# A change to a kernel

A Trainium2 kernel in raw Bass. Each change is traced through the code before it is run; then its result is given, and at the end why.

## The inputs

From the reference program:

~~~python
kernel_name = 'mk_xattn_ffn_d2_seqx_r4_af35d9'
~~~

The reference program's inputs, by name, type and shape:

~~~text
x: float32 [1, 2048, 256]
ctx_1024: float32 [1, 1601, 256]
mask_Bx1x1xS2_ff1: float32 [1, 1, 1, 1601]
mask_BxS2_bf0: bool [1, 1601]
L0_xattn_wq: float32 [256, 256]
L0_xattn_bq: float32 [256]
L0_xattn_wk: float32 [256, 256]
L0_xattn_bk: float32 [256]
L0_xattn_wv: float32 [256, 256]
L0_xattn_bv: float32 [256]
L0_xattn_wo: float32 [256, 256]
L0_xattn_bo: float32 [256]
L0_ffn_g_shared: float32 [256]
L0_ffn_W1_s: float32 [2, 256, 1024]
L0_ffn_b1_s: float32 [2, 1024]
L0_ffn_W2_s: float32 [2, 1024, 256]
L0_ffn_b2_s: float32 [2, 256]
L0_ffn_g_routed: float32 [256]
L0_ffn_W1_r: float32 [8, 256, 1024]
L0_ffn_b1_r: float32 [8, 1024]
L0_ffn_W2_r: float32 [8, 1024, 256]
L0_ffn_b2_r: float32 [8, 256]
L0_ffn_centroids: float32 [256, 8]
L1_xattn_Wq: float32 [256, 256]
L1_xattn_bq: float32 [256]
L1_xattn_Wk: float32 [256, 256]
L1_xattn_bk: float32 [256]
L1_xattn_Wv: float32 [256, 256]
L1_xattn_bv: float32 [256]
L1_xattn_Wo: float32 [256, 256]
L1_xattn_bo: float32 [256]
L1_ffn_theta: float32 [256, 256]
L1_ffn_phi: float32 [256, 256]
L1_ffn_theta_noise: float32 [256, 256]
L1_ffn_phi_noise: float32 [256, 256]
~~~

## The kernel

This version passes the check below. Parts that the changes do not touch are left out, as marked.

~~~python
import concourse.bass as bass
from concourse import mybir
from contextlib import ExitStack
F32 = mybir.dt.float32
BF16 = mybir.dt.bfloat16
F16 = mybir.dt.float16
F32R = mybir.dt.float32r
U8 = mybir.dt.uint8
ALU = mybir.AluOpType
ACT = mybir.ActivationFunctionType
AX = mybir.AxisListType
P = 128
S = 2048
KV = 1601
D = 256
DH = D // P
# ... lines 17 to 21 left out
CH = 512
NC = S // CH
TPC = CH // P
GROUP = 32
QH = P // GROUP
NQ = H // QH
UNITS = NC * NQ
PARTS = 2
PRODUCTS = ((0, 0), (0, 1), (1, 0))
HALF = P // 2
BLOCK_HEADS = P // HD
E_S, E_R = 2, 8
NE = E_S + E_R
HID = 1024
HT = HID // P
KCH = [(n, min(CH, KV - n)) for n in range(0, KV, CH)]
BCH = [(n, CH) for n in range(0, KV - CH, CH)] + [(KV - 66, 66)]
K_STACK = [0, 0, 1]
Q_STACK = [0, 1, 0]
SHIFT_ROW = HD * len(K_STACK)
MASK_ROW = SHIFT_ROW + PARTS
STACK = MASK_ROW + PARTS
WSCALE = 64.0
SAFE_SCORE = 68.0
LAMBDA = 3.0
# ... lines 47 to 52 stand in the diff
CUTS = NE * 4 * 2
CUTS_PER_UNIT = CUTS // UNITS
C_RING = 3
T = 256
MAX_STEPS = 2 * S // T + E_R - 1
SLOTS = (MAX_STEPS + 2) * T
FILLS = 10
WARM = 24
LN_EPS = 1e-5
RMS_EPS = float(2.0 ** -23)
ROUND = 1.5 * 2.0 ** 23
PAIRS = 2 * KT
S_RING = 3
P_RING = 3
Q_RING = 5
GATHERS = 2 * TPC
WAVE_AT = (2, 3, 5, 6, 8, 9)
TWO_PI = 6.283185307179586
class Core:
    pass
def m_of(t):
    return KLAST if t == KT - 1 else P
def side_pieces(layer):
    order = []
    for c in range(NC + 1):
        done, ahead = c >= 1, c + 1 < NC
        turns = [("turn", c + 1, 0), ("turn", c + 1, 1)] if ahead else []
        outs = [("out", c - 1, 0), ("out", c - 1, 1)] if done else []
        asked = [("query", c + 1, 0), ("query", c + 1, 1)] if ahead else []
        back = [("xturn", c - 1, 0), ("xturn", c - 1, 1)] if done else []
        if layer == 0:
            order += outs + turns + asked[:1] + back + asked[1:] + ([("logit", c - 1, 0)] if done else [])
        else:
            order += turns + outs if c >= 1 else outs + turns
            order += asked + back + ([("wave", c - 1, i) for i in range(TPC)] if done else [])
    return {name: n for n, name in enumerate(order)}
def attention(nc, g, layer):
    w = g.attn[layer]
    first = layer == 0
    at = side_pieces(layer)
    with ExitStack() as es:
        sb = lambda name, shape, dt: es.enter_context(nc.sbuf_tensor(f"{name}_{layer}", shape, dt))
        ps = lambda name, shape: es.enter_context(nc.psum_tensor(f"{name}_{layer}", shape, F32))
        sem = lambda name: nc.alloc_semaphore(name=f"{name}_{layer}")
        kst = sb("kst", [P, H // 2, KV + 1], F32)
        v = sb("v", [P, KT, NQ, QH, GROUP], F32)
        prob = sb("prob", [P, P_RING, QH, CH], F32)
        late_base = nc.sbuf_base
        late = sb("late", [P, 14 * CH], F32)
        xn = sb("xn", [P, TPC, D], F32)
        xpT = sb("xpT", [P, PARTS, DH, CH], F16)
        qparts = sb("qparts", [P, DH, PARTS, CH], F32R)
        scratch_base = nc.sbuf_base
        scratch = sb("scratch", [P, CH], F32)
        amat = nc.alloc_sbuf_tensor_at(f"amat_{layer}", [P, DH, P], F32R, offset=scratch_base)
        maskparts = nc.alloc_sbuf_tensor_at(f"maskparts_{layer}", [KT, PARTS, P], F32R, offset=scratch_base + DH * P * 4)
        wqp = sb("wqp", [P, PARTS, DH, D], F16)
        wo = sb("wo", [P, DH, D], F32)
        bo = sb("bo", [P, D], F32)
        bvp = sb("bvp", [P, DH], F32)
        bqk = sb("bqk", [P, 2, DH], F32)
        stats = sb("stats", [P, TPC, 6], F32)
        mv = sb("mv", [P, TPC, 2], F32)
        rstd = sb("rstd", [P, TPC], F32)
        ostats = sb("ostats", [P, TPC, 6], F32)
        omv = sb("omv", [P, TPC, 2], F32)
        ovar, orstd, orms, opow, oscale, ogrow, oshift = (
            sb(n, [P, TPC], F32) for n in ("ovar", "orstd", "orms", "opow", "oscale", "ogrow", "oshift"))
        maskt = sb("maskt", [KT, P], F32)
        masku8 = sb("masku8", [KT, P], U8)
        sizes = sb("sizes", [P, 4], F32)
# ... lines 124 to 139 left out
        wq = flat_prob[:, KT * D + 9 * D:KT * D + 11 * D].rearrange("p (c n) -> p c n", c=DH)
        if not first:
            wk, wv, wq = (g.pre[:, n:n + 2 * D].rearrange("p (c n) -> p c n", c=DH) for n in (0, 2 * D, 9 * D))
            bqrow = g.pre[0:1, 7 * D:9 * D].rearrange("p (b n) -> p b n", b=2)
        slow_kst = flat_prob[:, 0:KV + 1]
        slow_qst = flat_prob[:, KV + 1:KV + 1 + CH]
        M_LOADS = len(K_STACK)
        M_QLOADS = len(Q_STACK) + 1
        Q_LOADS = 2 * len(Q_STACK) + 2
        Q_FIRST = [QH * len(Q_STACK), *[2 * len(Q_STACK)] * (NQ - 1)]
        kparts = nc.alloc_sbuf_tensor_at(f"kparts_{layer}", [P, DH, PARTS, KV + 1], F32R, offset=late_base)
        zrow = late[0:2 * PARTS * H, 13 * CH:14 * CH]
        hpk = late[:, 0:2 * CH].rearrange("p (i s) -> p i s", i=2)
        osum = late[:, 2 * CH:3 * CH]
        spread = late[:, 3 * CH:4 * CH]
        square = [osum, spread]
        on = late[:, 4 * CH:6 * CH].rearrange("p (i d) -> p i d", d=D)
        if first:
            piece = [late[:, 6 * CH:7 * CH], late[:, 7 * CH:8 * CH], more[:, 0:CH]]
            halves = [h.bitcast(F16).rearrange("p (a n) -> p a n", a=2)
                      for h in (late[:, 8 * CH:9 * CH], late[:, 9 * CH:10 * CH], more[:, CH:2 * CH])]
            xhl = late[:, 10 * CH:12 * CH].bitcast(F16).rearrange("p (a h s) -> p a h s", a=2, h=DH)
            xrows = late[:, 12 * CH:14 * CH].bitcast(F16).rearrange("p (t a d) -> p t a d", t=TPC, a=2)
            zeros = late[:, 10 * CH:11 * CH]
        else:
            power = late[:, 6 * CH:14 * CH].rearrange("p (t d) -> p t d", d=D)
            back0 = qparts[:].bitcast(F32).rearrange("p o r (n d) -> p (o r n) d", d=D)
            back = g.ctxT[:].rearrange("p h k -> p (h k)")[:, 0:GATHERS * D].rearrange("p (n d) -> p n d", d=D)
        banks = ps("banks", [P, 2 * S_RING + 2, CH])
        score = [banks[:, 2 * i:2 * i + 2, :] for i in range(S_RING)]
        outp = [banks[:, 2 * S_RING + i, :] for i in range(2)]
        turn = [score[0][:, 0, :], score[0][:, 1, :]]
        pj = [score[1][:, 0, :], score[1][:, 1, :], score[2][:, 0, :]]
        nrm = score[2][:, 1, :]
        slow_score = [banks[:, 4 * i:4 * i + 4, :].rearrange("p b s -> p (b s)") for i in range(2)]
        tailbank = [score[0][:, 0, :], score[0][:, 1, :], score[1][:, 0, :], score[1][:, 1, :]]
        x_loaded = [sem(f"x_loaded{c}") for c in range(NC)]
        wq_loaded, wk_loaded, wv_loaded, wo_loaded = (sem(n) for n in ("wq_loaded", "wk_loaded", "wv_loaded", "wo_loaded"))
        ctx_loaded = [sem(f"ctx_loaded{n}") for n in range(len(KCH))]
        mask_loaded, zero_ready = sem("mask_loaded"), sem("zero_ready")
        prepared, sel_ready, v_cleared, mask_step, maskt_ready, heads_ready = (
            sem(n) for n in ("prepared", "sel_ready", "v_cleared", "mask_step", "maskt_ready", "heads_ready"))
        mask_stored, shift_stored, b_loaded, q_stored = (sem(n) for n in ("mask_stored", "shift_stored", "b_loaded", "q_stored"))
        kmask_loaded, shifts_loaded, m_shifted = sem("kmask_loaded"), sem("shifts_loaded"), sem("m_shifted")
        k_loaded = [sem(f"k_loaded{q}") for q in range(NQ)]
        q_loaded = [sem(f"q_loaded{b}") for b in range(Q_RING)]
        turned, untangled, projected, high_ready, k_split = (
            sem(n) for n in ("turned", "untangled", "projected", "high_ready", "k_split"))
        brow_ready, a_done, a_ready, product_ready, normed, sized = (
            sem(n) for n in ("brow_ready", "a_done", "a_ready", "product_ready", "normed", "sized"))
        widest_ready, flag_step, v_projected, v_ready = (
            sem(n) for n in ("widest_ready", "flag_step", "v_projected", "v_ready"))
        stat_step, var_ready, rstd_ready, xn_ready, q_split = (
            sem(n) for n in ("stat_step", "var_ready", "rstd_ready", "xn_ready", "q_split"))
        scores_done, exp_done, pv_done = sem("scores_done"), sem("exp_done"), sem("pv_done")
        bv_loaded, bo_loaded = sem("bv_loaded"), sem("bo_loaded")
        out_read, chain_step, hpk_done = sem("out_read"), sem("chain_step"), sem("hpk_done")
        side_done, side_free = sem("side_done"), sem("side_free")
# ... lines 198 to 202 left out
        if first:
            early_hidden, early_gelu, early_split = (sem(n) for n in ("early_hidden", "early_gelu", "early_split"))
# ... lines 205 to 219 left out
        m_gathered, m_mask, m_loaded, m_scored, m_topped, m_part, m_parts, m_stored, m_weight, m_step, m_kstored, m_qloaded = (
            sem(f"m_{n}") for n in ("gathered", "mask", "loaded", "scored", "topped", "part", "parts", "stored", "weight", "step", "kstored", "qloaded"))
        block = es.enter_context(nc.Block())
# ... lines 223 to 226 left out
        job = {name: n for n, name in enumerate(jobs)}
        highs = [j for j in jobs if j[0] != "y"]
        high = {name: n for n, name in enumerate(highs)}
# ... lines 230 to 235 left out
        def stack_rows(dram, part, quad, k0, k1):
            o, half = quad // 2, quad % 2
            rows = dram[part, o * P:(o + 1) * P, k0:k1]
# ... lines 239 to 243 left out
        def side_bank(name, c, i):
            u = unit_of(name, c, i)
            return outp[(u + 1) % 2] if u < UNITS else tailbank[at[name, c, i] % len(tailbank)]
# ... lines 247 to 251 left out
        def sides_before(u):
            return sum(unit_of(*name) < u for name in at)
# ... lines 254 to 274 left out
        def _(sp):
# ... lines 276 to 278 left out
            def store_queries(c, parts):
                for o in parts:
                    sp.wait_ge(side_free, at["query", c, o] + 1)
                    sp.dma_start(g.q_dram[:, o * P:(o + 1) * P, c * CH:(c + 1) * CH].rearrange("p r k -> r p k"),
                                 qparts[:, o, :, :].bitcast(F32)).then_inc(q_stored, 16)
            def load_queries(u):
# ... lines 285 to 287 left out
                for s, part in enumerate(Q_STACK):
                    rows = stack_rows(g.q_dram, part, quad, c * CH, (c + 1) * CH)
# ... lines 290 to 316 left out
            def store_operands(c):
                sp.wait_ge(side_free, at["xturn", c, 1] + 1)
# ... lines 319 to 328 left out
            def load_later_queries():
                for u in range(1, NQ):
                    for s, part in enumerate(Q_STACK):
                        rows = stack_rows(g.q_dram, part, u, 0, CH)
# ... lines 333 to 345 left out
            with nc.allow_non_contiguous_dma("bias columns"):
                for i, b in enumerate((w.bq, w.bk)):
# ... lines 348 to 393 left out
            with safe_is_off(sp):
# ... lines 395 to 407 left out
                with sp.Fori(0, DH) as o:
                    with sp.Fori(0, BLOCK_HEADS) as j:
                        h = o * BLOCK_HEADS + j
                        for s, p in enumerate(K_STACK):
                            rows = by_head(g.k_dram[p])[bass.ds(o, 1), bass.ds(j, 1)]
                            sp.dma_start(slow_kst[HD * s:HD * (s + 1), 0:KV], rows.rearrange("o j r k -> (o j r) k")).then_inc(m_loaded, 16)
                        with sp.Fori(0, NC) as c:
                            sp.wait_ge(m_topped, h * NT + c * TPC + 2)
                            for s, p in enumerate(Q_STACK):
# ... lines 417 to 485 left out
        def _(pool):
# ... lines 487 to 489 left out
            def load_projection():
# ... lines 491 to 495 left out
                with nc.allow_non_contiguous_dma("a bias per row of values"):
# ... lines 497 to 619 left out
        def _(act):
# ... lines 621 to 651 left out
            def values(t):
                m = m_of(t)
                act.wait_ge(v_projected, t + 1)
                for b in range(2):
                    src = outp[t % 2][0:m, 0:D].rearrange("p (i b j r) -> p b i j r", i=2, b=2, j=QH)[:, b]
                    dst = v[0:m, t, :, :, :].rearrange("p (i b) j n -> p b i j n", b=2)[:, b, :, :, HD * b:HD * (b + 1)]
                    ins = nc.scalar.activation(dst, src, ACT.Copy)
                    if b:
                        ins.then_inc(v_ready, 1)
# ... lines 661 to 677 left out
            if not first:
                for t in range(V_FIRST[layer]):
                    values(t)
# ... lines 681 to 684 left out
                for t in range(V_FIRST[layer], V_MORE[layer]):
                    values(t)
            for o in range(DH):
                high_part("q", o, 0)
            for t in range(V_MORE[layer], KT):
                values(t)
# ... lines 691 to 693 left out
            for u in range(UNITS):
                for n in range(PAIRS):
# ... lines 696 to 699 left out
                    nc.scalar.activation(prob[0:m, t % P_RING, 2 * (n % 2):2 * (n % 2) + 2, :],
                                         score[G % S_RING][0:m, :, :], ACT.Exp, scale=0.25 / WSCALE).then_inc(exp_done, 1)
            if first:
                act.wait_ge(g.b1_loaded, 16)
                nc.scalar.activation(g.b1[0:1, 1, 0:1], g.b1[0:1, 0, 0:1], ACT.Gelu)
                for k in range(EARLY * HT):
                    act.wait_ge(early_hidden, k + 1)
                    if k >= HB:
                        act.wait_ge(early_split, k - HB + 1)
                    for dst in (g.hid[:, k % HB, :], g.hh[:, k // HT, k % HT, :]):
                        nc.scalar.activation(dst, banks[:, HB + k % HB, :], ACT.Gelu, bias=g.b1[:, 0, k % HT:k % HT + 1],
                                             scale=1.0 / WSCALE).then_inc(early_gelu, 1)
            if not first:
# ... lines 713 to 718 left out
                for h in range(DH):
                    act.wait_ge(side_done, at["xturn", c, h] + 1)
                    nc.scalar.activation(xpT[:, 0, h, :], side_bank("xturn", c, h), ACT.Copy).then_inc(tail_high, 1)
                for i in range(TPC):
                    act.wait_ge(side_done, at["wave", c, i] + 1)
# ... lines 724 to 730 left out
        def _(dve):
# ... lines 732 to 846 left out
            for _, o, n in bounds:
# ... lines 848 to 855 left out
            with safe_is_off(dve):
                nc.vector.memset(g.marker[:], 0.0).then_inc(m_split, DH)
                for c in range(1, NC):
# ... lines 859 to 868 left out
                    for h in range(DH):
                        n = DH * (c - 1) + h + 1
                        dve.wait_ge(m_turned, n)
                        nc.vector.tensor_copy(xpT[:, 0, h, :], banks[:, h, :]).then_inc(m_high, 1)
                        dve.wait_ge(m_high, n)
                        nc.vector.tensor_tensor(xpT[:, 1, h, :], banks[:, h, :], xpT[:, 0, h, :], ALU.subtract).then_inc(m_copied, 1)
# ... lines 875 to 877 left out
                    for o in range(DH):
                        n = DH * (c - 1) + o + 1
                        dve.wait_ge(m_query, n)
                        nc.vector.tensor_scalar(qparts[:, o, 0, :], banks[:, DH + o, :], bqk[:, 0, o:o + 1], None, ALU.add).then_inc(m_step, 1)
                        dve.wait_ge(m_step, n)
                        nc.vector.scalar_tensor_tensor(qparts[:, o, 1, :], banks[:, DH + o, :], bqk[:, 0, o:o + 1],
# ... lines 884 to 901 left out
            def take(name, c, i):
                dve.wait_ge(side_done, at[name, c, i] + 1)
# ... lines 904 to 923 left out
            def cut(k):
                e, q, _ = piece_of(k)
# ... lines 926 to 938 left out
            def split_turned(bank, parts, h):
# ... lines 940 to 942 left out
                nc.vector.tensor_tensor(parts[:, 1, h, :], bank, parts[:, 0, h, :], ALU.subtract).then_inc(side_free, 1)
            def split_early(a, b):
                if first:
                    for k in range(a, b):
                        dve.wait_ge(early_gelu, 2 * k + 2)
                        nc.vector.tensor_tensor(g.hl[:, k // HT, k % HT, :], g.hid[:, k % HB, :], g.hh[:, k // HT, k % HT, :],
                                                ALU.subtract).then_inc(early_split, 1)
            def untangle(c, h):
                split_turned(take("turn", c, h), xpT, h)
            def split_query(c, o):
# ... lines 953 to 958 left out
                nc.vector.scalar_tensor_tensor(qparts[:, o, 1, :], bank, bqk[:, 0, o:o + 1], qparts[:, o, 0, :].bitcast(F32),
                                               ALU.add, ALU.subtract).then_inc(side_free, 1)
            def add_projection(c, i):
# ... lines 962 to 964 left out
                nc.vector.tensor_tensor(g.x[:, t:t + 2, :], g.x[:, t:t + 2, :], bank.rearrange("p (t d) -> p t d", d=D),
                                        ALU.add).then_inc(side_free, 1)
                dve.wait_ge(side_free, at["out", c, i] + 1)
# ... lines 968 to 975 left out
            def out_normalise(c):
# ... lines 977 to 984 left out
                for i, t in enumerate(tiles):
# ... lines 986 to 989 left out
            def add_norm(c):
                if first:
                    dve.wait_ge(oscale_step, 2 * c + 2)
                    dve.wait_ge(on_ready, TPC * (c + 1))
                    for i, t in enumerate(range(c * TPC, (c + 1) * TPC)):
# ... lines 995 to 1002 left out
            def take_logits(c):
# ... lines 1004 to 1006 left out
                nc.vector.tensor_copy(logit[:], bank[:, 0:TPC * 2 * E_R].rearrange("p (t e) -> p t e", t=TPC)).then_inc(side_free, 1)
                dve.wait_ge(side_free, at["logit", c, 0] + 1)
# ... lines 1009 to 1011 left out
            def take_wave(c, i):
# ... lines 1013 to 1019 left out
                nc.vector.tensor_tensor(spread, spread, bank, ALU.mult).then_inc(side_free, 1)
                dve.wait_ge(side_free, at["wave", c, i] + 1)
# ... lines 1022 to 1157 left out
            def take_last_turned(h):
                dve.wait_ge(tail_high, h + 1)
                nc.vector.tensor_tensor(xpT[:, 1, h, :], side_bank("xturn", NC - 1, h), xpT[:, 0, h, :], ALU.subtract).then_inc(side_free, 1)
# ... lines 1161 to 1175 left out
            split_early(0, HB)
# ... lines 1177 to 1179 left out
            split_early(HB, 2 * HB)
            out_normalise(c)
            split_early(2 * HB, 3 * HB)
# ... lines 1183 to 1186 left out
            split_early(3 * HB, EARLY * HT)
        @block.tensor
        def _(pe):
# ... lines 1190 to 1225 left out
            def query_products(bank, o, halves_of):
                for c in halves_of:
                    for k, (a, b) in enumerate(PRODUCTS):
# ... lines 1229 to 1282 left out
            if not first:
                for t in range(V_FIRST[layer]):
                    project_values(t)
                turn_x()
                for t in range(V_FIRST[layer], V_MORE[layer]):
# ... lines 1288 to 1297 left out
            rest = range(V_MORE[layer], KT)
            for i, (_, o, n) in enumerate(bounds):
# ... lines 1300 to 1305 left out
            with safe_is_off(pe):
                pe.wait_ge(v_ready, KT)
                with pe.Fori(1, NC) as c:
                    pe.wait_ge(m_xn, c * TPC)
                    for h in range(DH):
                        for i in range(TPC):
                            last = nc.tensor.transpose(banks[:, h, i * P:(i + 1) * P], xn[:, i, h * P:(h + 1) * P], g.ident[:])
# ... lines 1313 to 1315 left out
                    for o in range(DH):
                        query_products(banks[:, DH + o, :], o, range(DH)).then_inc(m_query, 1)
# ... lines 1318 to 1330 left out
            def scores(G):
                u, n = G // PAIRS, G % PAIRS
                q, t, m = u % NQ, n // 2, m_of(n // 2)
                if G >= S_RING:
                    pe.wait_ge(exp_done, G - S_RING + 1)
# ... lines 1336 to 1339 left out
                for a in range(2):
                    stack = slice(HALF * a, HALF * a + STACK)
                    last = nc.tensor.matmul(score[G % S_RING][0:m, a, :], kst[stack, 2 * q + n % 2, t * P:t * P + m].bitcast(F32R),
# ... lines 1343 to 1345 left out
            def outputs(u, t):
                m = m_of(t)
                if t == 0:
                    if u >= 2:
                        pe.wait_ge(out_read, u - 1)
                    if sides_before(u):
                        pe.wait_ge(side_free, sides_before(u))
# ... lines 1353 to 1358 left out
            def begin(name, c, i):
                u, n = unit_of(name, c, i), at[name, c, i]
                if u < UNITS:
                    if u:
                        pe.wait_ge(out_read, u)
                    if n:
                        pe.wait_ge(side_free, n)
                else:
                    pe.wait_ge(exp_done, UNITS * PAIRS)
                    pe.wait_ge(side_free, n - len(tailbank) + 1)
# ... lines 1369 to 1386 left out
            def query(c, o, k):
                if k == 0:
                    begin("query", c, o)
                    pe.wait_ge(side_free, at["turn", c, 1] + 1)
# ... lines 1391 to 1393 left out
            def logits(c):
                bank = begin("logit", c, 0)
                pe.wait_ge(cent_step, 4)
                pe.wait_ge(side_free, at["xturn", c, 1] + 1)
# ... lines 1398 to 1403 left out
            def wave(c, i, h):
                if h == 0:
                    begin("wave", c, i)
                    pe.wait_ge(side_free, at["xturn", c, 1] + 1)
                for k, (a, b) in enumerate(PRODUCTS):
# ... lines 1409 to 1415 left out
            for G in range(S_RING):
                scores(G)
            for u in range(UNITS):
                c, q = u // NQ, u % NQ
                for t in range(KT):
                    for G in (2 * (u * KT + t) + S_RING, 2 * (u * KT + t) + S_RING + 1):
# ... lines 1422 to 1442 left out
                        if t in (5, 7):
                            turn_tokens("xturn", c - 1, (t - 5) // 2, on)
                        if not first and t in (9, 10):
                            wave(c - 1, 0, t - 9)
                    if done and q == 3:
                        if first and t == 6:
                            logits(c - 1)
                        if not first and t in WAVE_AT:
                            wave(c - 1, 1 + WAVE_AT.index(t) // DH, WAVE_AT.index(t) % DH)
            def hidden_ahead(a, b):
                for k in range(a, b if first else a):
                    if k == 0:
                        pe.wait_ge(exp_done, UNITS * PAIRS)
                        pe.wait_ge(side_free, sides_before(UNITS))
                        pe.wait_ge(g.w0_loaded, 16)
                    if k % HT == 0:
                        pe.wait_ge(g.x_loaded[k // HT], 16)
                    if k == HB - 1:
                        pe.wait_ge(out_read, UNITS)
                    if k >= HB:
                        pe.wait_ge(early_gelu, 2 * (k - HB + 1))
                    n = 0
                    for part, x in PRODUCTS:
                        for d in range(DH):
                            last = nc.tensor.matmul(banks[:, HB + k % HB, :], g.w[0][:, d, part, k % HT * P:(k % HT + 1) * P],
# ... lines 1468 to 1473 stand in the diff
                for n in range(2):
                    project_out(c, i, n)
            hidden_ahead(6, 12)
# ... lines 1477 to 1486 stand in the diff
                        wave(c, i, h)
def experts(nc, g):
    UNITS = E_S * NC
    C1 = 6.28125
    C2 = 0.0019350051879882812
    C3 = TWO_PI - C1 - C2
    PI_IN = 3.1415925
    SUB = T // P
    ROUTE_AT = 3
    LAG = 4
    SCATTERS = 2
    SH = (UNITS - EARLY) * HT
    with ExitStack() as es:
        sb = lambda name, shape, dt: es.enter_context(nc.sbuf_tensor(f"{name}_d", shape, dt))
        ps = lambda name, shape: es.enter_context(nc.psum_tensor(f"{name}_d", shape, F32))
        sem = lambda name: es.enter_context(nc.semaphore(f"{name}_d"))
        held = sb("held", [P, g.held // 4], F32)
        w, xhl, b1, hid, hh, hl = g.w, g.xhl, g.b1, g.hid, g.hh, g.hl
        noise = sb("noise", [P, DH, 2, D], F32)
        angle = sb("angle", [P, DH, 2, D], F32)
        turns = sb("turns", [P, DH, 2, D], F32)
        xs = sb("xs", [P, SUB, 2 * D], F16)
        before = sb("before", [P, (g.pre_at - nc.sbuf_base) // 4], F32)
        kept = sb("kept", [P, 11 * D], F32)
        rows = sb("rows", [P, NT, 2, D], F16)
        lower = sb("lower", [P, E_R, E_R], F32)
        earlier = sb("earlier", [P, P], F32)
        every = sb("every", [P, P], F32)
        ident16 = sb("ident16", [P, P], F16)
        steps = sb("steps", [1, E_R + 1], mybir.dt.int32)
        spare = sb("spare", [P, 2 * PIECE + 5 * NT * E_R + NT + 6 * E_R], F32)
        b2 = sb("b2", [P, 2, D], F32)
        outb = sb("outb", [P, 2, D], F32)
        xsT = sb("xsT", [P, 2 * DH, T], F16)
        ys = sb("ys", [P, SUB, D], F32)
        equal, above = (spare[:, i * PIECE:(i + 1) * PIECE].rearrange("p (t e f) -> p t e f", e=E_R, f=E_R) for i in range(2))
        small = 2 * PIECE
        rank = spare[:, small:small + NT * E_R].rearrange("p (t e) -> p t e", e=E_R)
        pick, run = (spare[:, n:n + 2 * NT * E_R].rearrange("p (k t e) -> p k t e", k=2, e=E_R)
                     for n in (small + NT * E_R, small + 3 * NT * E_R))
        small += 5 * NT * E_R
        total = spare[:, small:small + NT]
        counts = spare[:, small + NT:small + NT + E_R]
        steps_of = spare[:, small + NT + E_R:small + NT + 4 * E_R].rearrange("p (a e) -> p a e", a=3)
        taken = spare[:, small + NT + 4 * E_R:small + NT + 6 * E_R].rearrange("p (a e) -> p a e", a=2)
        marker = sb("marker", [1, 1], F32)
        stored_credit = sb("stored_credit", [1, 1], F32)
        op = [ps(f"op{i}", [P, CH]) for i in range(TPC)]
        hp = [ps(f"hp{i}", [P, CH]) for i in range(HB)]
        takenp = op[TPC - 1][:, D:D + 2 * E_R].rearrange("p (a e) -> p a e", a=2)
        rowsT = op[SUB][:].bitcast(F16).rearrange("p (q n) -> p q n", n=T)
        rows_loaded0, shared_loaded, angle_loaded, angle_step, tables = (
            sem(n) for n in ("rows_loaded0", "shared_loaded", "angle_loaded", "angle_step", "tables"))
        w_loaded = [sem(f"w_loaded{b}") for b in range(2)]
        small_loaded = [sem(f"small_loaded{b}") for b in range(2)]
        route_step, counts_ready, taken_done, taken_read, routed = (
            sem(n) for n in ("route_step", "counts_ready", "taken_done", "taken_read", "routed"))
        hidden_done, gelu_done, hid_free = sem("hidden_done"), sem("gelu_done"), sem("hid_free")
        out_done, out_free, out_step = sem("out_done"), sem("out_free"), sem("out_step")
        rows_scattered = [sem(f"rows_scattered{i}") for i in range(SCATTERS)]
        result_stored, rows_loaded, rows_turned, rows_ready = (
            sem("result_stored"), sem("rows_loaded"), sem("rows_turned"), sem("rows_ready"))
        exp_done, sines_ready, sines_split = sem("exp_done"), sem("sines_ready"), sem("sines_split")
        step_done, ys_ready = sem("step_done"), sem("ys_ready")
        block = es.enter_context(nc.Block())
        def small_of(b):
            return 64 - 16 * (b == 0)
        def first_step(eng, e):
            return eng.value_load(steps[0:1, bass.ds(e, 1)], min_val=0, max_val=MAX_STEPS)
        def all_scattered(eng):
            for i in range(SCATTERS):
                eng.wait_ge(rows_scattered[i], 16 * len(range(i, 2 * NT, SCATTERS)))
        def w1_part(b, part, d, h):
            return w[b][:, d, part, h * P:(h + 1) * P]
        def w2_part(b, part, h):
            return w[b][:, DH + h // 4, part, (h % 4) * D:(h % 4 + 1) * D]
        @block.sync
        def _(sp):
# ... lines 1565 to 1577 left out
            for i, (a, b) in enumerate(((g.theta, g.theta_noise), (g.phi, g.phi_noise))):
# ... lines 1579 to 1600 left out
        def _(pool):
# ... lines 1602 to 1620 left out
        def _(act):
            def gelu(b, i, h, k, width):
                act.wait_ge(hidden_done, k + 1)
                act.wait_ge(hid_free, k + 1)
                for dst in (hid[:, h % HB, 0:width], hh[:, i, h, 0:width]):
                    nc.scalar.activation(dst, hp[h % HB][:, 0:width], ACT.Gelu, bias=b1[:, b, h:h + 1],
                                         scale=1.0 / WSCALE).then_inc(gelu_done, 1)
            nc.scalar.activation(g.gate[:], g.gate[:], ACT.Exp, scale=-1.0 / WSCALE).then_inc(exp_done, 1)
            for n in range(EARLY, UNITS):
                if n // NC == 1:
                    act.wait_ge(small_loaded[1], 32)
                for h in range(HT):
                    gelu(n // NC, n % 2, h, (n - EARLY) * HT + h, CH)
# ... lines 1634 to 1643 left out
            with act.Fori(0, E_R // 2) as turn:
                for b in range(2):
                    with act.Fori(first_step(act, turn * 2 + b), first_step(act, turn * 2 + (b + 1))) as step:
                        act.wait_ge(small_loaded[b], turn * 32 + small_of(b))
                        for h in range(HT):
                            gelu(b, 0, h, step * HT + (SH + h), T)
# ... lines 1650 to 1652 left out
            act.wait_ge(rows_loaded, first_step(act, E_R) * 16 + 32)
            nc.scalar.activation(marker[:], marker[:], ACT.Copy)
        @block.vector
        def _(dve):
            def wave_angles():
                cosines = angle[:, :, 0, :]
                dve.wait_ge(angle_loaded, 64)
                nc.vector.tensor_tensor(angle[:], angle[:], noise[:], ALU.add).then_inc(angle_step, 1)
                dve.wait_ge(angle_step, 1)
                nc.vector.tensor_scalar(turns[:], angle[:], 1.0 / TWO_PI, ROUND, ALU.mult, ALU.add).then_inc(angle_step, 1)
                dve.wait_ge(angle_step, 2)
                nc.vector.tensor_scalar_sub(turns[:], turns[:], ROUND).then_inc(angle_step, 1)
                dve.wait_ge(angle_step, 3)
                for n, part in enumerate((C1, C2, C3)):
                    nc.vector.scalar_tensor_tensor(angle[:], turns[:], -part, angle[:], ALU.mult, ALU.add).then_inc(angle_step, 1)
                    dve.wait_ge(angle_step, 4 + n)
                nc.vector.tensor_scalar(angle[:], angle[:], PI_IN, -PI_IN, ALU.min, ALU.max).then_inc(angle_step, 1)
                dve.wait_ge(angle_step, 7)
                nc.vector.scalar_tensor_tensor(cosines, cosines, -1.0, cosines, ALU.mult, ALU.min).then_inc(angle_step, 1)
                dve.wait_ge(angle_step, 8)
                nc.vector.tensor_scalar_add(cosines, cosines, TWO_PI / 4).then_inc(angle_step, 1)
            def split(i, h, k, width):
                dve.wait_ge(gelu_done, k * 2 + 2)
                nc.vector.tensor_tensor(hl[:, i, h, 0:width], hid[:, h % HB, 0:width], hh[:, i, h, 0:width], ALU.subtract).then_inc(hid_free, 1)
            def add_outputs(n):
                b, c = n // NC, n % NC
# ... lines 1679 to 1685 stand in the diff
            chain = [0]
            def link(instruction):
                chain[0] += 1
                instruction.then_inc(route_step, 1)
                dve.wait_ge(route_step, chain[0])
            def rank_experts():
                full = [P, NT, E_R, E_R]
                gate = g.gate
                dve.wait_ge(exp_done, 1)
                dve.wait_ge(tables, 5)
                other, own = gate[:].unsqueeze(2).broadcast_to(full), gate[:].unsqueeze(3).broadcast_to(full)
                link(nc.vector.tensor_scalar_add(rank, gate[:], 1.0))
                link(nc.vector.reciprocal(gate[:], rank))
                link(nc.vector.tensor_tensor(equal, other, own, ALU.is_equal))
                link(nc.vector.tensor_tensor(equal, equal, lower[:].unsqueeze(1).broadcast_to(full), ALU.mult))
                link(nc.vector.tensor_tensor(above, other, own, ALU.is_gt))
                link(nc.vector.tensor_tensor(above, above, equal, ALU.add))
                link(nc.vector.reduce_sum(rank, above, AX.X))
                link(nc.vector.reduce_sum(total, gate[:], AX.X))
                link(nc.vector.reciprocal(total, total))
                link(nc.vector.tensor_tensor(gate[:], gate[:], total.unsqueeze(2).broadcast_to([P, NT, E_R]), ALU.mult))
            def pick_experts():
                for k in range(2):
                    link(nc.vector.tensor_scalar(pick[:, k], rank, float(k), None, ALU.is_equal))
                    link(nc.vector.tensor_tensor(run[:, 0], pick[:, k], g.gate[:], ALU.mult))
                    link(nc.vector.reduce_sum(g.weight[:, k, :], run[:, 0], AX.X))
# ... lines 1712 to 1740 left out
            nc.vector.memset(marker[:], 0.0).then_inc(hid_free, HB)
# ... lines 1742 to 1745 left out
            for n in range(UNITS):
                if n % NC == 0:
                    dve.wait_ge(small_loaded[n // NC], 16 if n == 0 else 32)
                if EARLY <= n + 1 < UNITS:
                    for h in range(HT):
                        split((n + 1) % 2, h, (n + 1 - EARLY) * HT + h, CH)
# ... lines 1752 to 1758 left out
            with dve.Fori(0, E_R // 2) as turn:
                for b in range(2):
                    with dve.Fori(first_step(dve, turn * 2 + b), first_step(dve, turn * 2 + (b + 1))) as step:
                        dve.wait_ge(small_loaded[b], turn * 32 + small_of(b))
                        for h in range(HT):
                            split(0, h, step * HT + (SH + h), T)
# ... lines 1765 to 1768 left out
                                                           ALU.mult, ALU.add).then_inc(ys_ready, 1)
            waves = angle[:].rearrange("p c a n -> p c (a n)")
            dve.wait_ge(sines_ready, 1)
            nc.vector.tensor_scalar_mul(g.wave[:, 0], waves, WSCALE).then_inc(sines_split, 1)
            dve.wait_ge(sines_split, 1)
            nc.vector.scalar_tensor_tensor(g.wave[:, 1], waves, WSCALE, g.wave[:, 0], ALU.mult, ALU.subtract).then_inc(sines_split, 1)
            dve.wait_ge(result_stored, first_step(dve, E_R) * 16 + 16)
            nc.vector.memset(outb[:, 0, :], 0.0)
        @block.tensor
        def _(pe):
            def hidden_layer(n):
                b, c = n // NC, n % NC
                if b == 0 and c < NC - 1:
                    pe.wait_ge(g.x_loaded[c], 16)
                for h in range(HT):
                    m = (n - EARLY) * HT + h
                    if m >= HB:
                        pe.wait_ge(gelu_done, 2 * (m - HB + 1))
                    k = 0
                    for part, x in ((0, 0), (0, 1), (1, 0)):
                        for d in range(DH):
                            last = nc.tensor.matmul(hp[h % HB][:], w1_part(b, part, d, h), xhl[:, c, x, d, :],
                                                    start=(k == 0), stop=(k == 3 * DH - 1))
                            k += 1
                    last.then_inc(hidden_done, 1)
            def output_layer(n):
# ... lines 1795 to 1801 stand in the diff
                    for h in range(HT):
                        hs = slice(i * P, (i + 1) * P)
                        for k, (a, part) in enumerate(((hh, 0), (hh, 1), (hl, 0))):
                            last = nc.tensor.matmul(op[i][:, 0:D], a[:, n % 2, h, hs], w2_part(b, part, h),
                                                    start=(h == 0 and k == 0), stop=(h == HT - 1 and k == 2))
                    last.then_inc(out_done, 1)
            for n in range(UNITS):
                if EARLY <= n + 1 < UNITS:
                    if n + 1 == NC:
                        pe.wait_ge(shared_loaded, 16)
                    hidden_layer(n + 1)
                if n == ROUTE_AT:
                    pe.wait_ge(tables, 5)
                    pe.wait_ge(counts_ready, 1)
                    pe.wait_ge(out_free, n * TPC + TPC)
                    nc.tensor.matmul(takenp[:, 0, :], earlier[:], counts, start=True, stop=True).then_inc(taken_done, 1)
                    nc.tensor.matmul(takenp[:, 1, :], every[:], counts, start=True, stop=True).then_inc(taken_done, 1)
                output_layer(n)
            pe.wait_ge(out_free, E_S * NT + TPC)
            def turn_rows(step):
                pe.wait_ge(rows_loaded, step * 16 + 16)
                for i in range(SUB):
                    for q in range(2 * DH):
                        last = nc.tensor.transpose(rowsT[:, q, i * P:(i + 1) * P], xs[:, i, q * P:(q + 1) * P], ident16[:])
                last.then_inc(rows_turned, 1)
            def step_hidden(b, step, h):
                pe.wait_ge(gelu_done, step * (2 * HT) + 2 * (SH + h - HB + 1))
                k = 0
                for part, x in ((0, 0), (0, 1), (1, 0)):
                    for d in range(DH):
                        last = nc.tensor.matmul(hp[h % HB][:, 0:T], w1_part(b, part, d, h), xsT[:, x * DH + d, :],
# ... lines 1833 to 1835 left out
            def step_output(b, step, h):
                pe.wait_ge(hid_free, step * HT + (SH + HB + h + 1))
                if h == 0:
                    pe.wait_ge(ys_ready, step * SUB + SUB)
                for i in range(SUB):
                    for k, (a, part) in enumerate(((hh, 0), (hh, 1), (hl, 0))):
                        last = nc.tensor.matmul(op[i][:, 0:D], a[:, 0, h, i * P:(i + 1) * P], w2_part(b, part, h),
                                                start=(h == 0 and k == 0), stop=(h == HT - 1 and k == 2))
                if h == HT - 1:
# ... lines 1845 to 1847 left out
            with pe.Fori(0, E_R // 2) as turn:
                for b in range(2):
                    with pe.Fori(first_step(pe, turn * 2 + b), first_step(pe, turn * 2 + (b + 1))) as step:
                        pe.wait_ge(w_loaded[b], turn * 16 + 16)
                        pe.wait_ge(rows_ready, step + 1)
                        for h in range(HT):
# ... lines 1854 to 1857 left out
                        for h in range(HT - LAG, HT):
                            step_output(b, step, h)
def program(nc, a, out):
# ... lines 1861 to 1863 left out
    g.mask1 = a["mask_BxS2_bf0"]
    g.attn = []
    for layer, names in enumerate((("wq", "wk", "wv", "wo"), ("Wq", "Wk", "Wv", "Wo"))):
        w = Core()
        w.wq, w.wk, w.wv, w.wo = (a[f"L{layer}_xattn_{n}"] for n in names)
        w.bq, w.bk, w.bv, w.bo = (a[f"L{layer}_xattn_{n}"] for n in ("bq", "bk", "bv", "bo"))
        g.attn.append(w)
    g.g_shared, g.g_routed, g.centroids = a["L0_ffn_g_shared"], a["L0_ffn_g_routed"], a["L0_ffn_centroids"]
    g.w1_s, g.b1_s, g.w2_s, g.b2_s = (a[f"L0_ffn_{n}_s"] for n in ("W1", "b1", "W2", "b2"))
    g.w1_r, g.b1_r, g.w2_r, g.b2_r = (a[f"L0_ffn_{n}_r"] for n in ("W1", "b1", "W2", "b2"))
    g.theta, g.phi, g.theta_noise, g.phi_noise = (a[f"L1_ffn_{n}"] for n in ("theta", "phi", "theta_noise", "phi_noise"))
    g.out = out[0]
    g.k_dram = nc.dram_tensor("k_parts", [PARTS, D, KV], F32).ap()
    g.q_dram = nc.dram_tensor("q_parts", [PARTS, D, S], F32).ap()
    g.shift_dram = nc.dram_tensor("shift_parts", [2 * PARTS, H, S], F32).ap()
    g.mask_dram = nc.dram_tensor("mask_parts", [2 * PARTS, KV], F32).ap()
    g.w_dram = nc.dram_tensor("weight_parts", [NE, 4, P, 2 * PIECE], F16).ap()
    g.x_dram = nc.dram_tensor("x_parts", [NC, P, 2 * DH * CH], F16).ap()
    g.rows_dram = nc.dram_tensor("row_parts", [S, 2 * D], F16).ap()
    g.slot_dram = nc.dram_tensor("slot_rows", [SLOTS, 2 * D], F16).ap()
    g.result_dram = nc.dram_tensor("slot_results", [MAX_STEPS * T, D], F32).ap()
    g.w1_of = lambda e: g.w1_s[e - E_R] if e >= E_R else g.w1_r[e]
    g.w2_of = lambda e: g.w2_s[e - E_R] if e >= E_R else g.w2_r[e]
    with ExitStack() as es:
        sb = lambda name, shape, dt: es.enter_context(nc.sbuf_tensor(name, shape, dt))
        g.slots_filled, g.w0_loaded, g.cent_loaded, g.b1_loaded, g.pre_loaded = (
            es.enter_context(nc.semaphore(n)) for n in ("slots_filled", "w0_loaded", "cent_loaded", "b1_loaded", "pre_loaded"))
        g.x_loaded = [es.enter_context(nc.semaphore(f"operands_loaded{c}")) for c in range(NC - 1)]
        g.ident = sb("ident", [P, P], F32)
        g.headsel = sb("headsel", [P, GROUP], BF16)
        g.ownhead = sb("ownhead", [P, P], F32)
        g.expo = sb("expo", [P, TPC], F32)
        g.lane = sb("lane", [P, QH], F32)
        g.lanes = sb("lanes", [P, 2], F32)
        g.marker = sb("marker", [1, 1], F32)
        g.safe = sb("safe", [1, 1], mybir.dt.int32)
        g.x = sb("x", [P, NT, D], F32)
        g.ctxT = sb("ctxT", [P, DH, KV], F32)
        g.weight = sb("weight", [P, 2, NT], F32)
        g.slot = sb("slot", [P, 2, NT], mybir.dt.uint32)
        g.gate = sb("gate", [P, NT, E_R], F32)
        g.cent = sb("cent", [P, DH, E_R], F32)
        zone_base = nc.sbuf_base
        g.zone = sb("zone", [P, Q_RING * 2 * CH], F32)
        base = nc.sbuf_base + PARTS * DH * 2 * D * 2
        over = lambda name, shape, dt, at: nc.alloc_sbuf_tensor_at(name, shape, dt, offset=base + at)
        wide, pairs = 4 * 2 * PIECE * 2, (H // 2 - 2) * (KV + 1) * 4 - PARTS * DH * 2 * D * 2
        g.w = [over("w0", [P, 4, 2, PIECE], F16, 0),
               nc.alloc_sbuf_tensor_at("w1", [P, 4, 2, PIECE], F16, offset=zone_base + 2 * CH * 4)]
        g.xhl = over("xhl", [P, NC, 2, DH, CH], F16, wide)
        g.b1 = over("b1", [P, 2, HT], F32, wide + NC * 2 * DH * CH * 2)
        pairs = -(-pairs // 64) * 64
        g.hid = over("hid", [P, HB, CH], F32, pairs)
        g.hh = over("hh", [P, 2, HT, CH], F16, pairs + HB * CH * 4)
        g.hl = over("hl", [P, 2, HT, CH], F16, pairs + HB * CH * 4 + 2 * HT * CH * 2)
        g.held = pairs + HB * CH * 4 + 2 * 2 * HT * CH * 2
# ... lines 1920 to 1933 left out
def lane_by_lane(w):
    return w.reshape(*w.shape[:-1], DH, BLOCK_HEADS, HD).swapaxes(-1, -2).reshape(w.shape)
def kernel(**inputs):
# ... lines 1937 to 1941 left out
    for name in INPUTS:
# ... lines 1943 to 1945 left out
        aps[name] = nc.dram_tensor(f"in_{name}", v.shape, mybir.dt.from_np(v.dtype), kind="ExternalInput").ap()
# ... lines 1947 to 1950 left out
~~~

## The check

Each version is built for the chip and then run in the instruction-level simulator with its race detector on. The run must end, and the outputs must be finite and agree with the reference within bounds. A version can fail by a data race, a semaphore race, a deadlock, NaN or inf, wrong values, a read of memory that it has not written, or a refusal by the build. The simulator fills memory that was never written with NaN and refuses most reads of bytes that still belong to an earlier tile.

## Change 1, to the kernel above

~~~diff
--- before.py
+++ after.py
@@ -47,6 +47,7 @@
 PIECE = DH * HID // 2
 HPIECE = PIECE // 2
 EARLY = 2
+AHEAD = 1
 HB = 4
 V_FIRST = (0, 9)
 V_MORE = (0, 11)
@@ -1468,6 +1469,14 @@
                                                     g.xhl[:, k // HT, x, d, :], start=(n == 0), stop=(n == 3 * DH - 1))
                             n += 1
                     last.then_inc(early_hidden, 1)
+            def output_ahead(i):
+                pe.wait_ge(early_split, HT)
+                pe.wait_ge(side_free, max(n + 1 for n in at.values() if n % len(tailbank) == i))
+                for h in range(HT):
+                    for k, (a, part) in enumerate(((g.hh, 0), (g.hh, 1), (g.hl, 0))):
+                        nc.tensor.matmul(tailbank[i][:, 0:D], a[:, 0, h, i * P:(i + 1) * P],
+                                         g.w[0][:, DH + h // 4, part, (h % 4) * D:(h % 4 + 1) * D],
+                                         start=(h == 0 and k == 0), stop=(h == HT - 1 and k == 2))
             c = NC - 1
             hidden_ahead(0, 6)
             for i in range(DH):
@@ -1477,10 +1486,12 @@
             pe.wait_ge(on_ready, TPC * NC)
             for h in range(DH):
                 turn_tokens("xturn", c, h, on)
-            hidden_ahead(12, 14)
+            hidden_ahead(12, 15)
             if first:
                 logits(c)
-                hidden_ahead(14, EARLY * HT)
+                hidden_ahead(15, EARLY * HT)
+                for i in range(AHEAD):
+                    output_ahead(i)
             else:
                 for i in range(TPC):
                     for h in range(DH):
@@ -1679,7 +1690,8 @@
                 for i in range(TPC):
                     t = c * TPC + i
                     k = n * TPC + i
-                    dve.wait_ge(out_done, k + 1)
+                    if k >= AHEAD:
+                        dve.wait_ge(out_done, k + 1 - AHEAD)
                     nc.vector.scalar_tensor_tensor(outb[:, i % 2, :], op[i][:, 0:D], 1.0 / WSCALE, b2[:, b, :], ALU.mult, ALU.add).then_inc(out_step, 1)
                     dve.wait_ge(out_step, k + 1)
                     nc.vector.tensor_tensor(g.x[:, t, :], outb[:, i % 2, :], g.x[:, t, :], ALU.add).then_inc(out_free, 1)
@@ -1795,7 +1807,7 @@
                 b = n // NC
                 if n >= EARLY:
                     pe.wait_ge(hid_free, (n + 1 - EARLY) * HT + HB)
-                for i in range(TPC):
+                for i in range(0 if n else AHEAD, TPC):
                     pe.wait_ge(out_free, n * TPC + (i + 1))
                     if n == ROUTE_AT and i == TPC - 1:
                         pe.wait_ge(taken_read, 1)
~~~

### Trace

1. The hunks in order.
- Constants: `AHEAD = 1`.
- Attention PE: `output_ahead(i)` waits on `early_split` and `side_free`, then issues 24 matmuls into `tailbank[i][:, 0:D]` with no increment. It reads `g.hh`, `g.hl` and `g.w[0]`.
- PE tail: `hidden_ahead(12, 14)` becomes `(12, 15)`, and after `logits(c)` come `hidden_ahead(15, 16)` and `output_ahead(0)`.
- Experts DVE `add_outputs`: k=0 has no wait, and k≥1 waits `out_done >= k`.
- Experts PE `output_layer(0)`: i starts at 1, so there is one `out_done` increment fewer.

2. Do the moved hidden pieces close a cycle? PE piece k waits `early_gelu >= 2*(k-3)`. For k=12 that is 18, for k=14 it is 22, and 22 means both activations of piece 10. ACT piece 10 waits `early_hidden >= 11` and `early_split >= 7`. DVE has `split_early(HB, 2*HB)` and then `split_early(2*HB, 3*HB)` before the omitted lines 1183 to 1186. So split 7 comes without help from `logits`. If those omitted lines take the logits before `split_early(12, 16)`, DVE waits there for PE, which needs only piece 14 issued first, and piece 14 needs nothing from that later split. Piece 15 waits `early_gelu >= 24`, piece 11, which needs split 8. No cycle. Bank reuse: piece 14 uses bank 4+2=6, last used by piece 10, whose two reads are the 22 counted. Ordered.

3. Does `output_ahead(0)` hang? `early_split >= 8` is met by splits 0..7, which precede everything DVE does with the logits. For `side_free`, `at` has to be counted for layer 0: c=0 gives turn 2 and query 2, total 4; c=1 and c=2 give 9 each, total 22; c=3 has no `ahead`, so out 2, xturn 2, logit 1, total 27; c=4 gives 5, total 32. The last five are out 27 and 28, xturn 29 and 30, logit 31. Those with n%4==0 end at 28, so the wait is 29. `logits(c)` has already waited for `at["xturn", 3, 1] + 1` = 31, so this closes at once.

4. Is bank 0 free then? `tailbank[0]` is `score[0][:, 0, :]`, bank 0. Its last user is ("out", 3, 1), read by the `tensor_tensor` on `g.x` that carries the side_free increment; 29 covers it. Exp reads of the score banks ended with the `exp_done >= UNITS * PAIRS` wait. Logit 31 sits in 31%4=3, bank 3, so `take_logits` runs beside these matmuls in another bank. GELU reads of the last hidden pieces are in banks 4..7. No same-bank pair of engines.

5. Operands. The stationary is `a[:, 0, h, 0:128]`, F16 [128,128]; the moving is `g.w[0][:, DH + h // 4, part, (h % 4) * D:...]`, F16 [128,256]. For h=0: piece 2, columns 0..255. h=3: 768..1023, and PIECE = 2*1024//2 = 1024. h=7: piece 3, 768..1023. This equals `w2_part(0, part, h)`. The output is 256 fp32 in one bank. The `start` is at h=0,k=0 only and no other group is open in bank 0, so the zero-region rule on the Trainium skill's page "PSUM — Partial Sum Buffer" is kept. The products (hh,0), (hh,1), (hl,0) match `output_layer`.

6. Who wrote the operands? `hl` 0..7 is counted by `early_split >= 8`. Each such split waited `early_gelu >= 2k+2`, the second activation of piece k being the `g.hh` write, and ACT finished both, so hh is ordered through DVE. `g.w[0]`: hidden_ahead waits `w0_loaded >= 16` before its first piece. Whether that one completion carries pieces 2 and 3 of w0 too is in left-out lines. In printed code, `output_layer(0)` takes the same pieces with no load wait at all, and one full DMA increment is waited on a tensor laid out as [P,4,2,PIECE]. This points to one load of all four, but it stays a residual risk.

7. Does the sum survive until experts reads it? `banks` is [P, 8, 512] fp32, all eight banks, so it starts at bank 0. After its ExitStack closes, `op0` is the first `ps` in experts, 2 KiB, so bank 0: the same bytes as `tailbank[0]`. `op[0][:, 0:D]` names the same columns. In experts, PE output_layer(0) now writes op[1..3], banks 1..3. hp is banks 4..7. The next write of op[0] is n=1, i=0, waiting `out_free >= 5`. The final `pe.wait_ge(out_free, E_S * NT + TPC)` = 132 against 8... UNITS is E_S*NC = 8 and each gives 4 tiles, which is 32 = E_S*NT with NT 16.

8. Correction of the last number: E_S * NT + TPC = 2*16+4 = 36; the adds give 32, so the start credit is 4. Thus 5 is the add of tile 0, and the next overwrite is ordered after the read.

9. Is the read itself ordered after matmuls that carry no increment? DVE tile k=0 reads with no semaphore. Between lie the end of the attention Block and the start of the experts Block. The Trainium skill's PSUM page warns that a sequencer-only signal does not prove matmul completion, while a drain does. What the Block exit emits is not printed. The kernel may already lean on it: `nc.vector.memset(outb[:, 0, :], 0.0)` ends the experts block with no increment although layer 1 reuses that memory. So the boundary likely acts as a completion barrier in the passing kernel for DVE; the same for PE is likely.

10. Name change: data written as `banks` is read as `op0`. SBUF does the like already: `held` is laid over w0, xhl, hh and hl, and they are still read. Nothing is written by that allocation, so the bytes stay.

11. Counts of `out_done`. Increments: 3 for unit 0, then 4 each, total 31. DVE: k=1 waits 1, given by i=1. k=4 (n=1,i=0) waits 4, the fourth increment, i=0 of unit 1. k=31 waits 31. Exact. Are there other waiters? The routed loop has `step_done` and `ys_ready`, and some of the lines where they stand are left out; a separate semaphore suggests the routed part does not use out_done. SP reloads of w[0] and w[1] must wait on something hidden; a wait of out_done at 32 would hang, one on out_free would not. This cannot be settled from the print.

12. Neighbours. The ROUTE_AT write goes to op[3] columns 256 and up, after `out_free >= 16`, unchanged. Unit 2's GELU overwrites `hh[:, 0]` after PE's hidden_layer(2), issued after output_layer(0); MATMULs complete in program order on PE, so output_ahead's reads are long past. `out_step` still counts k+1. Layer 1 never calls output_ahead, since it sits under `if first`; with b = a, hidden_ahead is empty there.

13. Weighing. Every printed count, bank and shape agrees. The riskiest new access is the unsemaphored DVE read of `op[0][:, 0:D]` for k=0, closed by the boundary between the two `nc.Block()` bodies, with the overwrite closed by `pe.wait_ge(out_free, n * TPC + (i + 1))`. Left over are a hidden waiter on `out_done` (a hang) and the extent of the w0 load. The forecast is a pass.

Verdict before the run: it passes the check (chance of passing: 77 in 100).

### Result

The version read memory that it had not written, or went out of bounds.

~~~text
RuntimeError: Attempt to read data for psum tensor op0_d (id: 2) accessed memory that's potentially conflicting with
  - banks_0 (line 96, 
~~~

## Trying a fix

The message refuses a read of `op0_d` (id 2), because its bytes may still belong to `banks_0`; line 96 belongs to `banks_0`, and the text is cut after it. `output_ahead(0)` writes 256 columns through `tailbank[0]`, a view of `banks`. With `AHEAD = 1`, `output_layer(0)` starts at 1, so nothing writes `op[0]` before `add_outputs(0)` reads it for k=0. Same bytes are not enough: the reader must use the writer's tensor, as `g.hh` and `g.hl` do. The sum can therefore be evacuated through `tailbank` inside attention, into a tensor that both blocks name. `g.zone` outlives both, and `g.w[1]` starts only `2 * CH * 4` bytes into it. `op[i]` at k=0 is the only printed read with this slip.

~~~diff
--- before.py
+++ after.py
@@ -1187,4 +1187,9 @@
             add_norm(c)
             split_early(3 * HB, EARLY * HT)
+            if first:
+                for i in range(AHEAD):
+                    dve.wait_ge(early_hidden, EARLY * HT + i + 1)
+                    nc.vector.tensor_copy(g.zone[:, i * D:(i + 1) * D], tailbank[i][:, 0:D]).then_inc(early_split, 1)
+                    dve.wait_ge(early_split, EARLY * HT + i + 1)
         @block.tensor
         def _(pe):
@@ -1475,7 +1480,8 @@
                 for h in range(HT):
                     for k, (a, part) in enumerate(((g.hh, 0), (g.hh, 1), (g.hl, 0))):
-                        nc.tensor.matmul(tailbank[i][:, 0:D], a[:, 0, h, i * P:(i + 1) * P],
-                                         g.w[0][:, DH + h // 4, part, (h % 4) * D:(h % 4 + 1) * D],
-                                         start=(h == 0 and k == 0), stop=(h == HT - 1 and k == 2))
+                        last = nc.tensor.matmul(tailbank[i][:, 0:D], a[:, 0, h, i * P:(i + 1) * P],
+                                                g.w[0][:, DH + h // 4, part, (h % 4) * D:(h % 4 + 1) * D],
+                                                start=(h == 0 and k == 0), stop=(h == HT - 1 and k == 2))
+                last.then_inc(early_hidden, 1)
             c = NC - 1
             hidden_ahead(0, 6)
@@ -1693,5 +1699,6 @@
                     if k >= AHEAD:
                         dve.wait_ge(out_done, k + 1 - AHEAD)
-                    nc.vector.scalar_tensor_tensor(outb[:, i % 2, :], op[i][:, 0:D], 1.0 / WSCALE, b2[:, b, :], ALU.mult, ALU.add).then_inc(out_step, 1)
+                    total_of = g.zone[:, i * D:(i + 1) * D] if k < AHEAD else op[i][:, 0:D]
+                    nc.vector.scalar_tensor_tensor(outb[:, i % 2, :], total_of, 1.0 / WSCALE, b2[:, b, :], ALU.mult, ALU.add).then_inc(out_step, 1)
                     dve.wait_ge(out_step, k + 1)
                     nc.vector.tensor_tensor(g.x[:, t, :], outb[:, i % 2, :], g.x[:, t, :], ALU.add).then_inc(out_free, 1)
~~~

The 17th `early_hidden` increment completes after all 24 matmuls, so DVE copies a finished sum through its own name, and experts reads `g.zone`, which wrote it. The copy follows every score matmul in PE order, so the last queries in the zone are spent. `early_split` reaching 17 harms no earlier wait. The risks are a left-out use of the first 256 columns of `g.zone` and a left-out waiter on `out_done`; both look unlikely. Chance of passing: 80 in 100.

The patched version was refused by the build.

~~~text
DOES NOT COMPILE: [INTERNAL_ERROR] [NCC_INLA001] Unhandled exception with message: === BIR verification failed ===
Reason: Instruction output is consumed by FP32r matmult I-3680 but is not rounded to FP32r
Instruction: I-3358
Opcode: TensorCopy
Instruction Source: (TensorCopy: I-3358)Source Kernel "kernel:"File "kernel.py",line 1192
Output index: 0
Argument AP:
Access Pattern: [[5120,128],[1,256]]
Offset: 0
Memory Location: {zone}@SB<0,47808>(128x20480)#Internal DebugInfo: <zone||[128, 5120]>
[cut]
~~~

### A second try, on top of the first

The first try read the clash rightly, and its patch fell short: the build refuses it before the simulator runs. The message names the added `TensorCopy` of `[1,256]` into `zone`, [128, 5120], at offset 0. An FP32r matmul consumes that tensor, likely through the query ring, so a plain F32 copy into it is refused as not rounded. Rounding would cost the sum precision, so another holder is needed. `g.hid` is F32 and its printed readers are DVE subtractions; it lives through both blocks. Slot 0 is spent in attention once `early_split` reaches 16. In experts the first GELU of unit 2 overwrites it, and the `hid_free` credit of `HB` lets that happen before the add of tile 0. ACT must therefore wait for `out_step` 1.

~~~diff
--- before.py
+++ after.py
@@ -1189,6 +1189,7 @@
             if first:
                 for i in range(AHEAD):
+                    dve.wait_ge(early_split, EARLY * HT + i)
                     dve.wait_ge(early_hidden, EARLY * HT + i + 1)
-                    nc.vector.tensor_copy(g.zone[:, i * D:(i + 1) * D], tailbank[i][:, 0:D]).then_inc(early_split, 1)
+                    nc.vector.tensor_copy(g.hid[:, i, 0:D], tailbank[i][:, 0:D]).then_inc(early_split, 1)
                     dve.wait_ge(early_split, EARLY * HT + i + 1)
         @block.tensor
@@ -1645,4 +1646,6 @@
             nc.scalar.activation(g.gate[:], g.gate[:], ACT.Exp, scale=-1.0 / WSCALE).then_inc(exp_done, 1)
             for n in range(EARLY, UNITS):
+                if n == EARLY:
+                    act.wait_ge(out_step, AHEAD)
                 if n // NC == 1:
                     act.wait_ge(small_loaded[1], 32)
@@ -1699,5 +1702,5 @@
                     if k >= AHEAD:
                         dve.wait_ge(out_done, k + 1 - AHEAD)
-                    total_of = g.zone[:, i * D:(i + 1) * D] if k < AHEAD else op[i][:, 0:D]
+                    total_of = g.hid[:, i, 0:D] if k < AHEAD else op[i][:, 0:D]
                     nc.vector.scalar_tensor_tensor(outb[:, i % 2, :], total_of, 1.0 / WSCALE, b2[:, b, :], ALU.mult, ALU.add).then_inc(out_step, 1)
                     dve.wait_ge(out_step, k + 1)
~~~

`g.hid` already takes unrounded F32 writes from ACT, so the build should accept the copy. Its slot is read out before ACT passes `out_step` 1, and DVE reaches that add without needing a GELU of unit 2, so no cycle appears in the printed code. Left are a left-out waiter on `out_done`, a left-out use of `g.hid` between the blocks, and the simulator, which has not yet run this form. Chance of passing: 79 in 100.

The patched version passed the check.

The run confirms that the build takes `g.hid` as holder and that the check then passes; the patched version was not run on a chip. The patch cures the fault. The early output matmuls stay, but there is one more copy, and ACT may no longer start the GELUs of unit 2 before the first instruction of the add of tile 0 has completed. No run tested that ACT wait alone. The query ring as FP32r reader was a guess at left-out lines.

## Why change 1 failed

The deciding rule comes from the simulator's message and the stated check: a read through one PSUM tensor is refused while the bytes belong to another. Before the change, PE wrote each `op[i]` before DVE read it, so no read under that name met older bytes.

The second rule comes from the build: the output of a `TensorCopy` that it finds consumed by an FP32r matmul has to be rounded to FP32r. The message does not show whether the build goes by the whole tensor or by the part that is read, so a tensor that no such matmul reads is the safe holder for an exact F32 sum.

A chip knows no tensor names, and the Trainium skill's "PSUM — Partial Sum Buffer" says that nothing resets the data within a process. If `op0` lay at bank 0, as is likely, and the read came after the matmuls, the sum was there and only the checker objects. In change 1 the order from PE to DVE for this sum rested on the boundary between the Blocks, which is not printed.

The trace in hindsight. Step 10 went wrong. It saw the exact event, "data written as `banks` is read as `op0`", and closed it with "SBUF does the like already". That likeness is false. `w, xhl, b1, hid, hh, hl = g.w, g.xhl, g.b1, g.hid, g.hh, g.hl` reads those bytes through the same tensors that attention wrote. `held` only keeps the space, and no printed line reads it. Asking who first writes `op0_d` would have shown the failure.

Step 7 proved at most that the addresses match, and took bank 0 from allocation order. Its 132 for `E_S * NT + TPC` is wrong; step 8 corrects it to 36. Step 9 inferred a completion barrier from another unguarded use, which is no proof, and its `outb` memset has no printed later reader. The patched version no longer needs that inference for the PE write: DVE waits for `early_hidden` before it copies the sum. Step 13 called the read of `op[0][:, 0:D]` closed by the boundary between the Blocks, which speaks only of order, and left the change of tensor out of what remained open. The counts in steps 2, 3, 8 and 11 recount correctly.

To carry over. When a change moves a write into an earlier phase and leaves the read in a later one, check that both go through the same allocated tensor. Equal addresses under two PSUM tensors do not satisfy this simulator. A tensor chosen to carry the data across must also suit the build's rules for its other readers.
